# A change to a kernel

A Trainium2 kernel in raw Bass. Each change is traced through the code before it is run; then its result is given, and at the end why.

## The inputs

From the reference program:

~~~python
kernel_name = 'mk_macaron_d1_jaxref_r4_bab598'
_drawn_inputs = setup_inputs
def setup_inputs(seed: int=0):
    np.random.seed(seed)
    _w = jnp.asarray
    def _L0_attn_setup():
        import jax, jax.numpy as jnp
        import numpy as np
        import math
        HIDDEN = 512
        NUM_HEADS = 16
        HEAD_SIZE = HIDDEN // NUM_HEADS
        BATCH = 2
        SEQ = 512
        key = jax.random.key(seed)
        k_x, k_wq, k_bq, k_wo, k_bo = jax.random.split(key, 5)
        scale_in = 1.0 / math.sqrt(HIDDEN)
        return {'x': jax.random.normal(k_x, (BATCH, SEQ, HIDDEN), dtype=jnp.float32), 'Wqkv': jax.random.normal(k_wq, (HIDDEN, 3 * HIDDEN), dtype=jnp.float32) * scale_in, 'bqkv': jax.random.normal(k_bq, (3 * HIDDEN,), dtype=jnp.float32) * 0.01, 'Wo': jax.random.normal(k_wo, (HIDDEN, HIDDEN), dtype=jnp.float32) * scale_in, 'bo': jax.random.normal(k_bo, (HIDDEN,), dtype=jnp.float32) * 0.01}
    _L0_attn_in = _L0_attn_setup()
    def _L0_ffn_setup():
        import jax, jax.numpy as jnp
        import numpy as np
        B, S, D_IN, D_OUT = (4, 512, 512, 512)
        EPS = 1e-10
        key = jax.random.key(seed)
        kx, kw, kb = jax.random.split(key, 3)
        x = jax.random.normal(kx, (B, S, D_IN), dtype=jnp.float32)
        weight = jax.random.normal(kw, (D_OUT, D_IN), dtype=jnp.float32) * 0.02
        bias = jax.random.normal(kb, (D_OUT,), dtype=jnp.float32) * 0.02
        return {'x': x, 'weight': weight, 'bias': bias}
    _L0_ffn_in = _L0_ffn_setup()
    _d = {'L0_attn_x': _L0_attn_in['x'], 'L0_attn_Wqkv': _L0_attn_in['Wqkv'], 'L0_attn_bqkv': _L0_attn_in['bqkv'], 'L0_attn_Wo': _L0_attn_in['Wo'], 'L0_attn_bo': _L0_attn_in['bo'], 'L0_ffn_weight': _L0_ffn_in['weight'], 'L0_ffn_bias': _L0_ffn_in['bias']}
    _x0 = _d['L0_attn_x']
    _d['L0_attn_x'] = jax.random.normal(jax.random.fold_in(jax.random.key(seed), 1), (4, 1024, 512), dtype=_x0.dtype)
    del _x0
    return _d
def setup_inputs(seed=0):
    import zlib
    import numpy as np
    out = dict(_drawn_inputs(seed))
    spreads = {}
    factors = {'L0_attn_bqkv': 5.845, 'L0_attn_bo': 5.996}
    for name, (base, spread) in spreads.items():
        noise = np.random.default_rng([zlib.crc32(name.encode()), seed]).standard_normal(out[name].shape)
        drawn = base * np.exp(spread * noise) if base else spread * noise
        out[name] = jnp.asarray(drawn.astype(out[name].dtype))
    for name, factor in factors.items():
        out[name] = (out[name] * factor).astype(out[name].dtype)
    return out
~~~

## The kernel

This version passes the check below. Parts that the changes do not touch are left out, as marked.

~~~python
from contextlib import ExitStack
import concourse.bass as bass
from concourse import mybir
F32 = mybir.dt.float32
F32R = mybir.dt.float32r
BF16 = mybir.dt.bfloat16
ALU = mybir.AluOpType
ACT = mybir.ActivationFunctionType
AX = mybir.AxisListType.X
P = 128
B, S, D = 4, 1024, 512
HEADS, HD = 16, 32
TILES = S // P
KC = D // P
GROUPS = HEADS // 4
CW = 512
CHUNKS = S // CW
QPC = CW // P
SCALE = float(HD) ** -0.5
EPS_LN = 1e-5
EPS_FFN = 1e-10
NEG = -1e30
KQ = 3 * HD
HI, LO = 0, 1
K_, Q_ = 0, 1
W_COLUMN = {K_: D, Q_: 0}
RING = 4
STEPS = QPC + 2 * QPC
def step_of(i):
    c, kb = (0, i) if i < QPC else (1, i - QPC)
    return c, kb, max(0, P * kb - CW * c)
def diagonal(i):
    c, kb, _ = step_of(i)
    return kb >= QPC * c
def maxima(g, c):
    return [("A", g, h, QPC * c + r, kc) for h in range(4) for r in range(QPC) for kc in range(c + 1)]
def pieces(g):
    return [("P", g, K_, 0), ("P", g, Q_, 0), ("P", g, K_, 1), ("P", g, Q_, 1)]
AHEAD = 24
AHEAD_0 = 24
def share(work, n, i):
    part = work[len(work) * i // n:len(work) * (i + 1) // n]
    return part[:(len(part) + 1) // 2], part[(len(part) + 1) // 2:]
# ... lines 44 to 57 left out
def norm_parts(g, i):
    if i <= QPC:
        return 2 * g - 1, [i - 1] if g and i else []
    per = 2 if g + 1 == GROUPS else 1
    return 2 * g, [n for n in range(per * (i - QPC - 1), per * (i - QPC)) if n < 4]
# ... lines 63 to 91 left out
SLOTS = between()
EARLY = (0, 1, 2, 3)
FIRST_SLOT = 4
LAST_NORM = FIRST_SLOT + 1
ENDING = ("O", "T3", "F2")
OUT_SPLITS = {(2, 3): [0], (2, 5): [1], (2, 6): [2], (2, 7): [3], (2, 9): [4], (3, 5): [5], (3, 7): [6]}
class Order:
    def __init__(self, uses, slots, before, split_before):
        self.slots, self.before, self.split_before = slots, before, split_before
        self.uses = uses
        self.at = {u: n for n, u in enumerate(uses)}
        self.split = {u: n for n, u in enumerate([u for u in uses if u[0] in ("T1", "T2", "T3", "P", "M")])}
        assert len(self.at) == len(uses)
    def next(self, q):
        return self.slots[q + 1] if q + 1 < len(self.slots) else []
def flat(slots):
    return [u for s in slots for u in s]
SETUP_USES = 6
GROUP_USES = [u for g in range(GROUPS) for i in range(STEPS) for part in filler(g, i) for u in part]
HEAD = Order(flat([[u for u in s if u[0] not in ENDING] for s in SLOTS[FIRST_SLOT:]]),
             [[u for u in s if u[0] not in ENDING] for s in SLOTS], SETUP_USES, 0)
_BASE, _SPLIT = SETUP_USES + len(HEAD.uses), len(HEAD.split)
BODY = Order(GROUP_USES + flat(SLOTS[FIRST_SLOT:]), SLOTS, _BASE, _SPLIT)
TAIL = Order(GROUP_USES + flat([[u for u in s if u[0] in ENDING] for s in SLOTS[FIRST_SLOT:]]),
             [[u for u in s if u[0] in ENDING] for s in SLOTS], _BASE, _SPLIT)
R, NSPLIT = len(BODY.uses), len(BODY.split)
assert R % RING == 0
NEXT_W = [("WV", k) for k in range(KC)] + [("QK", g, j) for g in (0, 1) for j in (K_, Q_)]
WCHUNKS = [("QK", g, j) for g in (2, 3) for j in (K_, Q_)] + [("WO", g) for g in range(KC)] + NEXT_W
W, FIRST_W = len(WCHUNKS), len(NEXT_W)
WAT = {w: FIRST_W + n for n, w in enumerate(WCHUNKS)}
_P0 = [q for q, s in enumerate(SLOTS) if pieces(0)[-1] in s][0]
SPLIT_SLOTS = {4: NEXT_W[0], 5: NEXT_W[1], 6: NEXT_W[2], 7: NEXT_W[3], 8: NEXT_W[4], 9: NEXT_W[5],
               _P0 + 1: NEXT_W[6], _P0 + 2: NEXT_W[7]}
SPLIT_STEPS = {(0, 4): WCHUNKS[0], (0, 5): WCHUNKS[1], (1, 4): WCHUNKS[2], (1, 5): WCHUNKS[3],
               (3, 0): WCHUNKS[4], (3, 1): WCHUNKS[5], (3, 3): WCHUNKS[6], (3, 4): WCHUNKS[7]}
LOAD_SLOTS = {4: NEXT_W[2], 5: NEXT_W[3], 6: NEXT_W[4], 7: NEXT_W[5], 8: NEXT_W[6], 9: NEXT_W[7]}
LOAD_STEPS = {(0, 1): WCHUNKS[0], (0, 2): WCHUNKS[1], (1, 1): WCHUNKS[2], (1, 2): WCHUNKS[3],
              (2, 1): WCHUNKS[4], (2, 2): WCHUNKS[5], (3, 0): WCHUNKS[6], (3, 3): WCHUNKS[7],
              (3, 5): NEXT_W[0], (3, 6): NEXT_W[1]}
NS = 4 * STEPS * GROUPS
NSTEP = STEPS * GROUPS
NDIAG = 2 * QPC * GROUPS
NCH = CHUNKS * GROUPS
def macaron_kernel(nc, x, wqkv, bqkv, wo, bo, wf, bf, out):
    with ExitStack() as ctx:
        def sb(name, shape, dt=F32):
            return ctx.enter_context(nc.sbuf_tensor(name, shape, dt))
        def sem(name):
            return ctx.enter_context(nc.semaphore(name))
        xt = sb("xt", [P, TILES, D])
# ... lines 143 to 148 left out
        v = sb("v", [P, TILES, D])
        nat = sb("nat", [P, 2, 2, CW], F32R)
        kst = [sb(f"kst{n}", [P, CHUNKS, 4, CW], F32R) for n in range(2)]
        qst = [sb(f"qst{n}", [P, CHUNKS, 4, CW], F32R) for n in range(2)]
        prob = sb("prob", [P, 2, 4, CW])
        o32 = sb("o32", [P, 4, CW])
        rec = sb("rec", [P, CW])
        junk = sb("junk", [P, 2, CW], BF16)
        mask = sb("mask", [P, CW], BF16)
        ident = sb("ident", [P, P])
        ones = sb("ones", [P, P])
# ... lines 160 to 164 left out
        mv = sb("mv", [P, 3, TILES, 2])
        ve = sb("ve", [P, 3, TILES])
        rstd = sb("rstd", [P, 3, TILES])
        nmr = sb("nmr", [P, 3, TILES])
        mst = sb("mst", [P, 3, 4 * QPC])
        mcol = sb("mcol", [P, 4 * QPC])
        mrow = sb("mrow", [4 * QPC, 2, 2, P], F32R)
        scr = nc.dram_tensor("stack_scratch", [2, CHUNKS, 2, HD, 4, CW], F32, kind="Internal").ap()
        wvT, woT = qst[1], qst[0]
        bank = [ctx.enter_context(nc.psum_tensor(f"bank{n}", [P, CW], F32)) for n in range(8)]
        sbank, accv, accs = bank[4:6], bank[6], bank[7]
        ring_full, ring_free = sem("ring_full"), sem("ring_free")
        hi_done = sem("hi_done")
        s_full, s_exp = sem("s_full"), sem("s_exp")
        masked, step_used = sem("masked"), sem("step_used")
        acc_free = sem("acc_free")
        rec_done, norm_done = sem("rec_done"), sem("norm_done")
        o_hi, o_split = sem("o_hi"), sem("o_split")
        w_hi, w_split = sem("w_hi"), sem("w_split")
        st_done = [sem(f"st_done{n}") for n in range(3)]
        mv_done = [sem(f"mv_done{n}") for n in range(3)]
        ve_done = [sem(f"ve_done{n}") for n in range(3)]
        rs_done = [sem(f"rs_done{n}") for n in range(3)]
        nm_done = [sem(f"nm_done{n}") for n in range(3)]
        hn_done = [sem(f"hn_done{n}") for n in range(3)]
        xb_done = [sem(f"xb_done{n}") for n in range(3)]
        mcol_done = sem("mcol_done")
        x_in = [sem(f"x_in{t}") for t in range(TILES)]
        x_out = [sem(f"x_out{t}") for t in range(TILES)]
        staged = [sem(f"staged{n}") for n in range(2)]
        scr_in = sem("scr_in")
        stk_in = [[sem(f"stk_in{j}{c}") for c in range(CHUNKS)] for j in range(2)]
        mrow_in = [sem(f"mrow_in{c}") for c in range(CHUNKS)]
        set_wf, set_wo, set_b = sem("set_wf"), sem("set_wo"), sem("set_b")
        set_pool, set_dve = sem("set_pool"), sem("set_dve")
        def used(o, b, u):
            return (0 if o is HEAD else b * R) + (o.before + o.at[u] + 1)
        def started(b):
            return b * R + BODY.before
        def split(o, b, u):
            return (0 if o is HEAD else b * NSPLIT) + (o.split_before + o.split[u] + 1)
        def ring(o, u):
            return bank[(o.before + o.at[u]) % RING][:, :]
        def tile(b, t):
            return b * TILES + (t + 1)
        def exps(b, n):
            return b * NS + (n + 3)
        def stepped(b, n):
            return b * NSTEP + (n + 3)
        def evacuated(b, n):
            return b * NCH + (n + 2)
        def normed(b, n):
            return b * NCH + (n + 2)
        def out_split(b, n):
            return b * NCH + (n + 5)
        def wsplit(o, b, w):
            return NEXT_W.index(w) + 1 if o is HEAD else b * W + (WAT[w] + 1)
        def group(b, g, per):
            return b * (GROUPS * per) + per * (g + 1)
        def source(w):
            if w[0] == "QK":
                at = W_COLUMN[w[2]] + P * w[1]
                return wqkv[:, at:at + P].rearrange("(k p) n -> p k n", p=P)
            if w[0] == "WO":
                return wo[P * w[1]:P * w[1] + P, :]
            return wqkv[P * w[1]:P * w[1] + P, 2 * D:3 * D]
        def target(w, part):
            if w[0] == "QK":
                return wqk[:, part, w[2], :, :].rearrange("p k n -> p (k n)")
            return (woT if w[0] == "WO" else wvT)[:, part, w[1], :]
        def stage_as(w, n):
            return stage[:, n, :].rearrange("p (k n) -> p k n", k=KC) if w[0] == "QK" else stage[:, n, :]
        def blocks(o, u):
            return ring(o, u).rearrange("p (k n) -> p k n", k=KC)
        def bias_of(j, g):
            return bqk[:, KC * (j == K_) + g:KC * (j == K_) + g + 1]
# ... lines 241 to 243 left out
        def _(sp):
# ... lines 245 to 252 left out
            def load_weights(o, b, w):
                n = wsplit(o, b, w) - 1
                slot = (NEXT_W.index(w) if o is HEAD else WAT[w]) % 2
                if o is not HEAD or NEXT_W.index(w) >= 2:
                    sp.wait_ge(w_split, n - 1)
                sp.dma_start(stage_as(w, slot), source(w)).then_inc(staged[slot], 16)
            def stack(o, b, u, first_free):
# ... lines 260 to 269 left out
                n = pieces(g).index(u)
                sp.wait_ge(scr_in, nb * (GROUPS * 128) + (128 * g + 32 * (n + 1)))
                both = lay.rearrange("l r h n -> (l r) h n")
                dst = (kst, qst)[j][g % 2]
                pair, single = ((0, 2 * HD), (2 * HD, KQ)) if j == K_ else ((HD, KQ), (0, HD))
                sp.dma_start(dst[pair[0]:pair[1], c, :, :].bitcast(F32), both).then_inc(stk_in[j][c], 16)
                sp.dma_start(dst[single[0]:single[1], c, :, :].bitcast(F32), both[0:HD]).then_inc(stk_in[j][c], 16)
            def rows(o, b, u):
                _, g, c = u
                sp.wait_ge(ring_free, used(o, b, u))
                for part in (HI, LO):
                    row = KQ + part
                    sp.dma_start(qst[g % 2][row:row + 1, c, :, :].rearrange("p h n -> p (h n)").bitcast(F32),
                                 mrow[:, c, part, :].bitcast(F32)).then_inc(mrow_in[c], 16)
            def event(o, b, u):
                if u[0] == "P":
                    stack(o, b, u, b * NS + 4 * STEPS * (u[1] - 1) if u[1] >= 2 else None)
                elif u[0] == "M":
                    rows(o, b, u)
                elif u[0] == "F2":
                    t = u[1]
                    sp.wait_ge(ring_free, used(o, b, u))
                    sp.sem_inc(sp_past, 1)
                    sp.dma_start(out[b, P * t:P * t + P, :], xt[:, t, :]).then_inc(x_out[t], 16)
            def slot(o, b, q):
                if o is BODY and q:
                    for u in o.slots[q - 1]:
                        if u[0] == "F2":
                            t = u[1]
                            sp.wait_ge(x_out[t], b * 16 + 16)
                            sp.sem_inc(sp_past, 1)
                            sp.dma_start(xt[:, t, :], x[b + 1, P * t:P * t + P, :]).then_inc(x_in[t], 16)
                for u in o.slots[q]:
                    event(o, b, u)
                if o is not TAIL and q in LOAD_SLOTS:
                    load_weights(o, b, LOAD_SLOTS[q])
            def sequence(o, b):
                for g in range(GROUPS):
                    for i in range(STEPS):
                        if g == GROUPS - 1 and i >= STEPS - FIRST_SLOT:
                            slot(o, b, i - STEPS + FIRST_SLOT)
                        else:
                            for part in filler(g, i):
                                for u in part:
                                    event(o, b, u)
                        if (g, i) in LOAD_STEPS and not (o is TAIL and LOAD_STEPS[g, i] in NEXT_W):
                            load_weights(o, b, LOAD_STEPS[g, i])
                for q in range(FIRST_SLOT, len(SLOTS)):
                    slot(o, b, q)
            for w in NEXT_W[0:2]:
                load_weights(HEAD, -1, w)
            for q in range(FIRST_SLOT, len(SLOTS)):
                slot(HEAD, -1, q)
            with sp.Fori(0, B - 1) as b:
                sequence(BODY, b)
            sequence(TAIL, B - 1)
            for t in range(TILES):
                sp.wait_ge(x_out[t], 16 * B)
        @block.gpsimd
        def _(pool):
            nc.gpsimd.memset(ident[:, :], 0.0).then_inc(set_pool, 1)
            nc.gpsimd.memset(mask[:, :], 0.0).then_inc(set_pool, 1)
            nc.gpsimd.memset(ones[:, :], 1.0).then_inc(set_pool, 1)
            nc.gpsimd.memset(small[:, 4:5], -0.5).then_inc(set_pool, 1)
            pool.wait_ge(set_pool, 4)
            nc.gpsimd.affine_select(out=ident[:, :], in_=ident[:, :], compare_op=ALU.not_equal, fill=1.0, base=0,
                                    pattern=[[-1, P]], channel_multiplier=1).then_inc(set_pool, 1)
            nc.gpsimd.affine_select(out=mask[:, CW - P:CW], in_=mask[:, CW - P:CW], compare_op=ALU.is_ge, fill=NEG,
                                    base=0, pattern=[[-1, P]], channel_multiplier=1).then_inc(set_pool, 1)
            pool.wait_ge(set_pool, 6)
            pool.wait_ge(set_b, 48)
            nc.gpsimd.tensor_scalar(hb[:, :], hb[:, :], 0.5, 0.0, ALU.mult, ALU.add).then_inc(o_split, 4)
            pool.wait_ge(o_split, 4)
            def weights(o, b, w):
                slot = (NEXT_W.index(w) if o is HEAD else WAT[w]) % 2
                pool.wait_ge(w_hi, wsplit(o, b, w))
                nc.gpsimd.tensor_tensor(target(w, LO), stage[:, slot, :], target(w, HI).bitcast(F32), ALU.subtract)\
                    .then_inc(w_split, 1)
            def rsqrt(b, l, t):
                pool.wait_ge(mv_done[l], tile(b, t))
                pool.sem_inc(pool_past, 1)
                nc.gpsimd.tensor_scalar(ve[:, l, t:t + 1], mv[:, l, t, 1:2], 1.0, EPS_LN, ALU.mult, ALU.add)\
                    .then_inc(ve_done[l], 1)
                pool.wait_ge(ve_done[l], tile(b, t))
                nc.gpsimd.tensor_tensor(rstd[:, l, t:t + 1], ve[:, l, t:t + 1], small[:, 4:5], ALU.pow)\
                    .then_inc(rs_done[l], 1)
            def add_bias(b, l, t):
                pool.wait_ge(hn_done[l], tile(b, t))
                nc.gpsimd.tensor_tensor(xt[:, t, :], xt[:, t, :], (bo2 if l == 1 else hb)[:, :], ALU.add)\
                    .then_inc(xb_done[l], 1)
            def split_output(b, n):
                g, c = n // CHUNKS, n % CHUNKS
                hi, lo = (hT[:, part, g, CW * c:CW * c + CW] for part in (HI, LO))
                pool.wait_ge(o_hi, b * NCH + (n + 1))
                nc.gpsimd.tensor_tensor(lo, o32[:, n % 4, :], hi.bitcast(F32), ALU.subtract).then_inc(o_split, 1)
            def step(b, g, i):
                if diagonal(i):
                    n = STEPS * g + i
                    off = step_of(i)[2]
                    pool.wait_ge(s_exp, exps(b, 4 * n + 3))
                    part = prob[:, n % 2, :, off:off + P]
                    pool.sem_inc(pool_past, 1)
                    nc.gpsimd.affine_select(out=part, in_=part, compare_op=ALU.is_ge, fill=0.0, base=0,
                                            pattern=[[0, 4], [1, P]], channel_multiplier=-1).then_inc(masked, 1)
            def slot(o, b, q):
                now, after = o.slots[q], o.next(q)
                for kind, t in [u for u in now if u[0] in ("F1", "O")]:
                    rsqrt(*((b + 1, 1) if kind == "F1" else (b, 2)), t)
                for t in [u[1] for u in after if u[0] == "T1"]:
                    rsqrt(b + 1, 0, t)
                for kind, t in [u for u in now if u[0] in ("T1", "T2", "T3")]:
                    l = int(kind[1]) - 1
                    add_bias(b if l == 2 else b + 1, l, t)
                if o is not TAIL and q in SPLIT_SLOTS:
                    weights(o, b, SPLIT_SLOTS[q])
                if q == LAST_NORM and o is not HEAD:
                    split_output(b, 7)
            def sequence(o, b):
                for g in range(GROUPS):
                    for i in range(STEPS):
                        step(b, g, i)
                        for n in OUT_SPLITS.get((g, i), []):
                            split_output(b, n)
                        if (g, i) in SPLIT_STEPS:
                            weights(o, b, SPLIT_STEPS[g, i])
                        if g == GROUPS - 1 and i >= STEPS - FIRST_SLOT:
                            slot(o, b, i - STEPS + FIRST_SLOT)
                for q in range(FIRST_SLOT, len(SLOTS)):
                    slot(o, b, q)
            for q in range(FIRST_SLOT, len(SLOTS)):
                slot(HEAD, -1, q)
            with pool.Fori(0, B - 1) as b:
                sequence(BODY, b)
            sequence(TAIL, B - 1)
        @block.vector
        def _(dve):
            def filled(n):
                return dve.wait_ge(ring_full, n)
            wn, wt = prob[:, 0, :, :], prob[:, 1, :, :]
            dve.wait_ge(set_wf, 16)
            nc.vector.tensor_reduce(small[:, 0:1], wn.rearrange("p k n -> p (k n)"), AX, ALU.add,
                                    apply_absolute_value=True).then_inc(set_dve, 1)
            filled(1)
            nc.vector.tensor_scalar(small[:, 1:2], bank[0][:, 0:1], 1.0 / (D * D), None, ALU.mult).then_inc(ring_free, 1)
            dve.wait_ge(ring_free, 1)
            nc.vector.tensor_scalar(small[:, 2:3], small[:, 1:2], EPS_FFN, 0.5, ALU.add, ALU.mult).then_inc(set_dve, 1)
            nc.vector.tensor_scalar(small[:, 5:6], small[:, 1:2], 0.5, None, ALU.mult).then_inc(set_dve, 1)
            dve.wait_ge(set_dve, 3)
            nc.vector.tensor_scalar(small[:, 3:4], small[:, 2:3], -1.0, None, ALU.mult).then_inc(set_dve, 1)
            dve.wait_ge(set_dve, 4)
            flat = [a.rearrange("p k n -> p (k n)") for a in (wn, wt)]
            nc.vector.tensor_scalar(flat[1], flat[0], small[:, 3:4], None, ALU.is_lt).then_inc(set_dve, 1)
            dve.wait_ge(set_dve, 5)
            nc.vector.scalar_tensor_tensor(flat[1], flat[0], small[:, 2:3], flat[1], ALU.is_gt, ALU.subtract)\
                .then_inc(set_dve, 1)
            dve.wait_ge(set_b, 48)
            dve.wait_ge(set_pool, 6)
            for k in range(KC):
                nc.vector.tensor_scalar(o32[:, 0, P * k:P * k + P], ones[:, :], bqk[:, 2 * KC + k:2 * KC + k + 1], None,
                                        ALU.mult).then_inc(set_dve, 1)
            for n in range(2):
                nc.vector.memset(kst[n][KQ:KQ + 2, :, :, :].bitcast(F32), 1.0).then_inc(set_dve, 1)
            nc.vector.memset(rec[:, :], 0.0).then_inc(norm_done, 1)
            dve.wait_ge(norm_done, 1)
            for k in range(KC):
                filled(2 + k)
                nc.vector.tensor_copy(wfT[:, k, :], bank[(1 + k) % RING][:, :]).then_inc(ring_free, 1)
            filled(6)
            nc.vector.tensor_tensor(bo2[:, :], bank[5 % RING][:, :], bo2[:, :], ALU.add).then_inc(ring_free, 1)
            def stats(o, run, b, l, t):
                if l == 0:
                    dve.wait_ge(x_in[t], b * 16 + 16)
                else:
                    dve.wait_ge(ring_free, used(o, run, (("F1", "O")[l - 1], t)))
                s = st6[:, l, t % 2, :]
                nc.vector.bn_stats(s, xt[:, t, :]).then_inc(st_done[l], 1)
                dve.wait_ge(st_done[l], tile(b, t))
                dve.sem_inc(dve_past, 1)
                nc.vector.bn_aggr(mv[:, l, t, :], s).then_inc(mv_done[l], 1)
            def shift(b, l, t):
                dve.wait_ge(rs_done[l], tile(b, t))
                nc.vector.scalar_tensor_tensor(nmr[:, l, t:t + 1], mv[:, l, t, 0:1], -1.0, rstd[:, l, t:t + 1],
                                               ALU.mult, ALU.mult).then_inc(nm_done[l], 1)
            def low(o, b, u, dst, src, hi, first=None):
                dve.wait_ge(hi_done, split(o, b, u))
                if first is None:
                    i = nc.vector.tensor_tensor(dst, src, hi.bitcast(F32), ALU.subtract)
                else:
                    i = nc.vector.scalar_tensor_tensor(dst, src, first[0], hi.bitcast(F32), first[1], ALU.subtract)
                i.then_inc(ring_free, 1)
            def residual(o, b, u, nb, l):
                t = u[1]
                dve.wait_ge(ring_full, used(o, b, u))
                dve.wait_ge(xb_done[l], tile(nb, t))
                if l == 1:
                    nc.vector.tensor_tensor(xt[:, t, :], ring(o, u), xt[:, t, :], ALU.add).then_inc(ring_free, 1)
                else:
                    nc.vector.scalar_tensor_tensor(xt[:, t, :], ring(o, u), small[:, 5:6], xt[:, t, :],
                                                   ALU.mult, ALU.add).then_inc(ring_free, 1)
            def maximum(o, b, u):
# ... lines 470 to 473 left out
                if kc < c:
                    nc.vector.tensor_reduce(mst[:, 1, at:at + 1], ring(o, u), AX, ALU.max).then_inc(ring_free, 1)
                else:
                    n = P * (r + 1)
# ... lines 478 to 482 left out
                if u == maxima(g, 1)[-1]:
                    dve.wait_ge(ring_free, used(o, b, u))
                    nc.vector.tensor_tensor(mcol[:, :], mst[:, 1, :], mst[:, 2, :], ALU.max).then_inc(mcol_done, 1)
            def invert(b, n, part):
                if part == 0:
                    dve.wait_ge(acc_free, evacuated(b, n))
                at = slice(P * part, P * part + P)
                nc.vector.reciprocal(rec[:, at], rec[:, at]).then_inc(rec_done, 1)
            def normalise(b, n):
                dve.wait_ge(rec_done, b * (4 * NCH) + 4 * (n + 1))
                nc.vector.tensor_tensor(o32[:, n % 4, :], o32[:, n % 4, :], rec[:, :], ALU.mult).then_inc(norm_done, 1)
            def use(o, b, u):
                if u[0] == "A":
                    maximum(o, b, u)
                elif u[0] == "V":
                    dve.wait_ge(ring_full, used(o, b, u))
                    nc.vector.tensor_copy(v[:, u[1], :], ring(o, u)).then_inc(ring_free, 1)
                elif u[0] == "P":
                    _, g, j, c = u
                    low(o, b, u, nat[:, j, LO, :], ring(o, u), nat[:, j, HI, :], (bias_of(j, g), ALU.add))
                elif u[0] == "M":
                    c = u[2]
                    low(o, b, u, mrow[:, c, LO, :], ring(o, u)[0:4 * QPC, 0:P], mrow[:, c, HI, :], (-1.0, ALU.mult))
                elif u[0] == "T2":
                    at = slice(P * u[1], P * u[1] + P)
                    low(o, b, u, hT[:, LO, :, at], blocks(o, u), hT[:, HI, :, at])
                elif u[0] in ("T1", "T3"):
                    which = (u[0] == "T3") * 1
                    low(o, b, u, hts[:, which, LO, :, :], blocks(o, u), hts[:, which, HI, :, :])
                else:
                    residual(o, b, u, *{"F1": (b + 1, 0), "O": (b, 1), "F2": (b, 2)}[u[0]])
            def slot(o, b, q):
                parts = list(range(2 * (q - FIRST_SLOT), min(2 * (q - FIRST_SLOT) + 2, 4))) if q >= FIRST_SLOT else []
                if o is HEAD:
                    parts = []
                for u in o.slots[q]:
                    use(o, b, u)
                    if u[0] == "F1":
                        stats(o, b, b + 1, 1, u[1])
                    if u[0] == "O":
                        stats(o, b, b, 2, u[1])
                    if parts and parts[0] % 2 == 0:
                        invert(b, NCH - 1, parts.pop(0))
                for part in parts:
                    invert(b, NCH - 1, part)
                if parts and q == LAST_NORM:
                    normalise(b, NCH - 1)
                after = [u[1] for u in o.next(q) if u[0] == "T1"]
                for t in after:
                    stats(o, b, b + 1, 0, t)
                for kind, t in [u for u in o.slots[q] if u[0] in ("F1", "O")]:
                    shift(*((b + 1, 1) if kind == "F1" else (b, 2)), t)
                for t in after:
                    shift(b + 1, 0, t)
            def sequence(o, b):
                for n in range(NSTEP):
                    g, i = n // STEPS, n % STEPS
                    if g == GROUPS - 1 and i >= STEPS - FIRST_SLOT:
                        slot(o, b, i - STEPS + FIRST_SLOT)
                        continue
                    first, second = filler(g, i)
                    for u in first:
                        use(o, b, u)
                    chunk, parts = norm_parts(g, i)
                    for part in parts:
                        invert(b, chunk, part)
                    for u in second:
                        use(o, b, u)
                    if 3 in parts:
                        normalise(b, chunk)
                for q in range(FIRST_SLOT, len(SLOTS)):
                    slot(o, b, q)
            for q in range(FIRST_SLOT, len(SLOTS)):
                slot(HEAD, -1, q)
            with dve.Fori(0, B - 1) as b:
                sequence(BODY, b)
            sequence(TAIL, B - 1)
        @block.scalar
        def _(act):
            act.wait_ge(set_pool, 6)
            nc.scalar.activation(small[:, 6:7], ones[:, 0:1], ACT.Exp).then_inc(s_exp, 2)
            nc.scalar.activation(small[:, 7:8], ones[:, 0:1], ACT.Identity).then_inc(acc_free, 1)
            act.wait_ge(set_b, 48)
            def normal(b, l, t):
                act.wait_ge(nm_done[l], tile(b, t))
                nc.scalar.activation(hn[:, l, :], xt[:, t, :], ACT.Identity, bias=nmr[:, l, t:t + 1],
                                     scale=rstd[:, l, t:t + 1]).then_inc(hn_done[l], 1)
            def high(o, b, u):
                kind = u[0]
                act.wait_ge(ring_full, used(o, b, u))
                if kind == "P":
                    _, g, j, c = u
                    n = pieces(g).index(u)
                    if g or n >= 2:
                        nb = b if g else b + 1
                        act.wait_ge(scr_in, nb * (GROUPS * 128) + (128 * g + 32 * (n - 1)))
                    i = nc.scalar.activation(nat[:, j, HI, :], ring(o, u), ACT.Identity, bias=bias_of(j, g))
                elif kind == "M":
                    i = nc.scalar.activation(mrow[:, u[2], HI, :], ring(o, u)[0:4 * QPC, 0:P], ACT.Identity, scale=-1.0)
                elif kind == "T2":
                    i = nc.scalar.activation(hT[:, HI, :, P * u[1]:P * u[1] + P], blocks(o, u), ACT.Identity)
                else:
                    i = nc.scalar.activation(hts[:, (kind == "T3") * 1, HI, :, :], blocks(o, u), ACT.Identity)
                i.then_inc(hi_done, 1)
            def evacuate(b, n):
                act.wait_ge(step_used, stepped(b, n // 2 * STEPS + (QPC - 1, STEPS - 1)[n % 2]))
                act.wait_ge(norm_done, normed(b, n - 1))
                nc.scalar.activation(rec[:, :], accs[:, :], ACT.Identity)
                act.wait_ge(o_split, out_split(b, n - 4))
                nc.scalar.activation(o32[:, n % 4, :], accv[:, :], ACT.Identity).then_inc(acc_free, 1)
            def high_weights(o, b, w):
                n = NEXT_W.index(w) if o is HEAD else WAT[w]
                slot = n % 2
                act.wait_ge(staged[slot], (0 if o is HEAD else b * (W * 8)) + 16 * (n // 2 + 1))
                nc.scalar.activation(target(w, HI), stage[:, slot, :], ACT.Identity).then_inc(w_hi, 1)
            def high_output(b, n):
                g, c = n // CHUNKS, n % CHUNKS
                act.wait_ge(norm_done, normed(b, n))
                nc.scalar.activation(hT[:, HI, g, CW * c:CW * c + CW], o32[:, n % 4, :], ACT.Identity).then_inc(o_hi, 1)
            def slot(o, b, q):
                for u in o.slots[q]:
                    if u in o.split:
                        high(o, b, u)
                for kind, t in [u for u in o.next(q) if u[0] in ("T1", "T2", "T3")]:
                    l = int(kind[1]) - 1
                    normal(b if l == 2 else b + 1, l, t)
                if q == LAST_NORM and o is not HEAD:
                    high_output(b, NCH - 1)
                if o is not TAIL and q in SPLIT_SLOTS:
                    if q == FIRST_SLOT and o is BODY:
                        act.wait_ge(s_full, b * NS + NS)
                    if q == _P0 + 1:
                        act.wait_ge(ring_full, used(o, b, pieces(0)[-1]))
                    high_weights(o, b, SPLIT_SLOTS[q])
            def sequence(o, b):
                for n in range(NSTEP):
                    g, i = n // STEPS, n % STEPS
                    off = step_of(i)[2]
                    act.wait_ge(step_used, stepped(b, n - 2))
                    for h in range(4):
                        act.wait_ge(s_full, b * NS + (4 * n + h + 1))
                        nc.scalar.activation(prob[:, n % 2, h, off:CW], sbank[h % 2][:, off:CW], ACT.Exp, scale=SCALE)\
                            .then_inc(s_exp, 1)
# ... lines 626 to 636 left out
                    for m in OUT_SPLITS.get((g, i), []):
                        if m == 0:
                            act.wait_ge(ring_full, used(o, b, pieces(3)[-1]))
                        high_output(b, m)
                    if (g, i) in SPLIT_STEPS:
                        if i == 4 and g < 2:
                            act.wait_ge(ring_full, used(o, b, pieces(g + 1)[-1]))
                        if i == 0 and g == 3:
                            act.wait_ge(s_full, b * NS + 3 * 4 * STEPS)
                        high_weights(o, b, SPLIT_STEPS[g, i])
                evacuate(b, NCH - 1)
                for q in range(FIRST_SLOT, len(SLOTS)):
                    slot(o, b, q)
            for q in range(FIRST_SLOT, len(SLOTS)):
                slot(HEAD, -1, q)
            with act.Fori(0, B - 1) as b:
                sequence(BODY, b)
            sequence(TAIL, B - 1)
        @block.tensor
        def _(pe):
            pe.wait_ge(set_pool, 6)
            pe.wait_ge(set_dve, 1)
            nc.tensor.matmul(bank[0][:, 0:1], ones[:, :], small[:, 0:1], start=True, stop=True).then_inc(ring_full, 1)
            pe.wait_ge(set_dve, 6)
            for k in range(KC):
                if k == KC - 1:
                    pe.wait_ge(ring_free, 1)
                for o in range(KC):
                    t = nc.tensor.transpose(bank[(1 + k) % RING][:, P * o:P * o + P], prob[:, 1, o, P * k:P * k + P],
                                            ident[:, :])
                t.then_inc(ring_full, 1)
            pe.wait_ge(set_dve, 6 + KC)
            pe.wait_ge(set_wo, 16)
            pe.wait_ge(ring_free, 2)
            for k in range(KC):
                m = nc.tensor.matmul(bank[5 % RING][:, :], o32[:, 0, P * k:P * k + P], v[:, k, :], start=(k == 0),
                                     stop=(k == KC - 1))
                if k == 0:
                    m.then_inc(step_used, 2)
            m.then_inc(ring_full, 1)
            def products(o, u, left, right, chunks=range(KC)):
                terms = [(k, x, y) for k in chunks for x, y in ((HI, HI), (LO, HI), (HI, LO))]
                for n, (k, x, y) in enumerate(terms):
                    m = nc.tensor.matmul(ring(o, u)[:, :], left(x, k), right(y, k), start=(k == 0 and n == 0),
                                         stop=(k == KC - 1 and n == len(terms) - 1))
                if KC - 1 in chunks:
                    m.then_inc(ring_full, 1)
            def output(o, b, u, groups):
                t = u[1]
                if groups[0] == 0:
                    pe.wait_ge(ring_free, used(o, b, u) - RING)
                pe.wait_ge(w_split, wsplit(o, b, ("WO", groups[-1])))
                pe.wait_ge(o_split, out_split(b, CHUNKS * groups[-1] + t // QPC))
                products(o, u, lambda x, k: hT[:, x, k, P * t:P * t + P], lambda y, k: woT[:, y, k, :], groups)
            def use(o, b, u):
                kind = u[0]
                if kind == "O":
                    output(o, b, u, [GROUPS - 1] if u[1] in EARLY else list(range(GROUPS)))
                    return
                pe.wait_ge(ring_free, used(o, b, u) - RING)
                if kind in ("T1", "T2", "T3"):
                    l, t = int(kind[1]) - 1, u[1]
                    pe.wait_ge(hn_done[l], tile(b if l == 2 else b + 1, t))
                    for k in range(KC):
                        m = nc.tensor.transpose(ring(o, u)[:, P * k:P * k + P], hn[:, l, P * k:P * k + P],
                                                ident[:, :])
                    m.then_inc(ring_full, 1)
                elif kind in ("F1", "F2"):
                    t = u[1]
                    pe.wait_ge(ring_free, used(o, b, ("T" + ("1" if kind == "F1" else "3"), t)))
                    for k in range(KC):
                        for part in (HI, LO):
                            m = nc.tensor.matmul(ring(o, u)[:, :], hts[:, (kind == "F2") * 1, part, k, :], wfT[:, k, :],
                                                 start=(k == 0 and part == HI), stop=(k == KC - 1 and part == LO))
                    m.then_inc(ring_full, 1)
                elif kind == "V":
                    t = u[1]
                    pe.wait_ge(ring_free, used(o, b, ("T2", t)))
                    pe.wait_ge(w_split, wsplit(o, b, ("WV", KC - 1)))
                    products(o, u, lambda x, k: hT[:, x, k, P * t:P * t + P], lambda y, k: wvT[:, y, k, :])
                elif kind == "P":
                    _, g, j, c = u
                    if g == 0:
                        pe.wait_ge(ring_free, used(o, b, ("T2", QPC * c + QPC - 1)))
                        pe.wait_ge(w_split, wsplit(o, b, ("QK", g, j)))
                    elif g == 1:
                        pe.wait_ge(w_split, b * W + FIRST_W)
                    else:
                        pe.wait_ge(w_split, wsplit(o, b, ("QK", g, j)))
                    products(o, u, lambda x, k: wqk[:, x, j, k, :], lambda y, k: hT[:, y, k, CW * c:CW * c + CW])
                elif kind == "A":
                    _, g, h, qb, kc = u
                    c, r = qb // QPC, qb % QPC
                    if h == 0 and r == 0 and kc == 0:
                        nb = b if g else b + 1
                        pe.wait_ge(stk_in[K_][c], group(nb, g, 32))
                        pe.wait_ge(stk_in[Q_][c], group(nb, g, 32))
                    n = CW if kc < c else max(2 * P, P * (r + 1))
                    nc.tensor.matmul(ring(o, u)[:, 0:n], qst[g % 2][0:KQ, c, h, P * r:P * r + P],
                                     kst[g % 2][0:KQ, kc, h, 0:n], start=True, stop=True).then_inc(ring_full, 1)
                elif kind == "M":
                    _, g, c = u
                    if c == 0:
                        pe.wait_ge(ring_free, used(o, b, maxima(g, 0)[-1]))
                    else:
                        pe.wait_ge(mcol_done, b * GROUPS + (g + 1))
                    nc.tensor.transpose(ring(o, u)[0:4 * QPC, 0:P], mst[:, 0, :] if c == 0 else mcol[:, :], ident[:, :])\
                        .then_inc(ring_full, 1)
            def scores(b, n, h):
                g, i = n // STEPS, n % STEPS
                c, kb, off = step_of(i)
                off = min(off, 2 * P)
                if h == 0 and kb == 0:
                    pe.wait_ge(mrow_in[c], group(b, g, 32))
                pe.wait_ge(s_exp, exps(b, 4 * n + h - 2))
                nc.tensor.matmul(sbank[h % 2][:, off:CW], kst[g % 2][0:KQ + 2, kb // QPC, h, P * (kb % QPC):P * (kb % QPC) + P],
                                 qst[g % 2][0:KQ + 2, c, h, off:CW], start=True, stop=True).then_inc(s_full, 1)
            def values(b, n):
                g, i = n // STEPS, n % STEPS
                c, kb, off = step_of(i)
                if kb == 0:
                    pe.wait_ge(acc_free, evacuated(b, 2 * g + c - 1))
                if n == 0:
                    pe.wait_ge(ring_free, started(b))
                if diagonal(i):
                    pe.wait_ge(masked, b * NDIAG + (2 * QPC * g + i % QPC + (QPC if c else 0) + 1))
                else:
                    pe.wait_ge(s_exp, exps(b, 4 * n + 3))
                for h in range(4):
                    nc.tensor.matmul(accv[HD * h:HD * h + HD, off:CW], v[:, kb, P * g + HD * h:P * g + HD * h + HD],
                                     prob[:, n % 2, h, off:CW], start=(kb == 0), stop=(kb == QPC * (c + 1) - 1))
            def sums(b, n):
                c, kb, off = step_of(n % STEPS)
                for h in range(4):
                    m = nc.tensor.matmul(accs[HD * h:HD * h + HD, off:CW], ones[:, 0:HD], prob[:, n % 2, h, off:CW],
                                         start=(kb == 0), stop=(kb == QPC * (c + 1) - 1))
                m.then_inc(step_used, 1)
            def sequence(o, b):
                for n in range(NSTEP):
                    g, i = n // STEPS, n % STEPS
                    first, second = filler(g, i)
                    if g == GROUPS - 1 and i >= STEPS - FIRST_SLOT:
                        first, second = o.slots[i - STEPS + FIRST_SLOT], []
                    scores(b, n, 0)
                    scores(b, n, 1)
                    for u in first:
                        use(o, b, u)
                    if g == GROUPS - 1 and i - 4 in EARLY:
                        output(o, b, ("O", i - 4), list(range(GROUPS - 1)))
                    if n:
                        values(b, n - 1)
                    scores(b, n, 2)
                    scores(b, n, 3)
                    for u in second:
                        use(o, b, u)
                    if n:
                        sums(b, n - 1)
                values(b, NSTEP - 1)
                sums(b, NSTEP - 1)
                for q in range(FIRST_SLOT, len(SLOTS)):
                    for u in o.slots[q]:
                        use(o, b, u)
            for q in range(FIRST_SLOT, len(SLOTS)):
                for u in HEAD.slots[q]:
                    use(HEAD, -1, u)
            with pe.Fori(0, B - 1) as b:
                sequence(BODY, b)
            sequence(TAIL, B - 1)
_INS = ["L0_attn_x", "L0_attn_Wqkv", "L0_attn_bqkv", "L0_attn_Wo", "L0_attn_bo", "L0_ffn_weight", "L0_ffn_bias"]
_OUTS = [((4, 1024, 512), "float32")]
def kernel(**inputs):
# ... lines 808 to 813 left out
    for name in _INS:
        a = _np.ascontiguousarray(inputs[name])
        arrays[f"in_{name}_dram"] = a
        args.append(nc.dram_tensor(f"in_{name}_dram", a.shape, _mybir.dt.from_np(a.dtype), kind="ExternalInput").ap())
    for i, (shape, dtype) in enumerate(_OUTS):
        dt = _mybir.dt.from_np(_np.dtype(dtype))
        args.append(nc.dram_tensor(f"out_{i}_dram", shape, dt, kind="ExternalOutput").ap())
# ... lines 821 to 825 left out
~~~

## The check

Each version is built for the chip and then run in the instruction-level simulator with its race detector on. The run must end, and the outputs must be finite and agree with the reference within bounds. A version can fail by a data race, a semaphore race, a deadlock, NaN or inf, wrong values, a read of memory that it has not written, or a refusal by the build. The simulator fills memory that was never written with NaN and refuses most reads of bytes that still belong to an earlier tile.

## Change 1, to the kernel above

~~~diff
--- before.py
+++ after.py
@@ -124,7 +124,7 @@
 SPLIT_SLOTS = {4: NEXT_W[0], 5: NEXT_W[1], 6: NEXT_W[2], 7: NEXT_W[3], 8: NEXT_W[4], 9: NEXT_W[5],
                _P0 + 1: NEXT_W[6], _P0 + 2: NEXT_W[7]}
 SPLIT_STEPS = {(0, 4): WCHUNKS[0], (0, 5): WCHUNKS[1], (1, 4): WCHUNKS[2], (1, 5): WCHUNKS[3],
-               (3, 0): WCHUNKS[4], (3, 1): WCHUNKS[5], (3, 3): WCHUNKS[6], (3, 4): WCHUNKS[7]}
+               (3, 0): WCHUNKS[4], (3, 1): WCHUNKS[5], (3, 2): WCHUNKS[6], (3, 4): WCHUNKS[7]}
 LOAD_SLOTS = {4: NEXT_W[2], 5: NEXT_W[3], 6: NEXT_W[4], 7: NEXT_W[5], 8: NEXT_W[6], 9: NEXT_W[7]}
 LOAD_STEPS = {(0, 1): WCHUNKS[0], (0, 2): WCHUNKS[1], (1, 1): WCHUNKS[2], (1, 2): WCHUNKS[3],
               (2, 1): WCHUNKS[4], (2, 2): WCHUNKS[5], (3, 0): WCHUNKS[6], (3, 3): WCHUNKS[7],
@@ -177,7 +177,8 @@
         hi_done = sem("hi_done")
         s_full, s_exp = sem("s_full"), sem("s_exp")
         masked, step_used = sem("masked"), sem("step_used")
-        acc_free = sem("acc_free")
+        value_done = sem("value_done")
+        accv_free, acc_free = sem("accv_free"), sem("acc_free")
         rec_done, norm_done = sem("rec_done"), sem("norm_done")
         o_hi, o_split = sem("o_hi"), sem("o_split")
         w_hi, w_split = sem("w_hi"), sem("w_split")
@@ -337,6 +338,9 @@
             nc.gpsimd.affine_select(out=mask[:, CW - P:CW], in_=mask[:, CW - P:CW], compare_op=ALU.is_ge, fill=NEG,
                                     base=0, pattern=[[-1, P]], channel_multiplier=1).then_inc(set_pool, 1)
             pool.wait_ge(set_pool, 6)
+            for n in range(2):
+                nc.gpsimd.memset(kst[n][KQ:KQ + 2, :, :, :].bitcast(F32), 1.0).then_inc(set_pool, 1)
+            pool.wait_ge(set_pool, 8)
             pool.wait_ge(set_b, 48)
             nc.gpsimd.tensor_scalar(hb[:, :], hb[:, :], 0.5, 0.0, ALU.mult, ALU.add).then_inc(o_split, 4)
             pool.wait_ge(o_split, 4)
@@ -427,8 +431,6 @@
             for k in range(KC):
                 nc.vector.tensor_scalar(o32[:, 0, P * k:P * k + P], ones[:, :], bqk[:, 2 * KC + k:2 * KC + k + 1], None,
                                         ALU.mult).then_inc(set_dve, 1)
-            for n in range(2):
-                nc.vector.memset(kst[n][KQ:KQ + 2, :, :, :].bitcast(F32), 1.0).then_inc(set_dve, 1)
             nc.vector.memset(rec[:, :], 0.0).then_inc(norm_done, 1)
             dve.wait_ge(norm_done, 1)
             for k in range(KC):
@@ -512,20 +514,19 @@
                 else:
                     residual(o, b, u, *{"F1": (b + 1, 0), "O": (b, 1), "F2": (b, 2)}[u[0]])
             def slot(o, b, q):
-                parts = list(range(2 * (q - FIRST_SLOT), min(2 * (q - FIRST_SLOT) + 2, 4))) if q >= FIRST_SLOT else []
-                if o is HEAD:
-                    parts = []
+                parts = [2 * (q - FIRST_SLOT), 2 * (q - FIRST_SLOT) + 1] \
+                    if o is not HEAD and FIRST_SLOT <= q <= LAST_NORM else []
                 for u in o.slots[q]:
                     use(o, b, u)
                     if u[0] == "F1":
                         stats(o, b, b + 1, 1, u[1])
                     if u[0] == "O":
                         stats(o, b, b, 2, u[1])
-                    if parts and parts[0] % 2 == 0:
+                    if len(parts) == 2:
                         invert(b, NCH - 1, parts.pop(0))
                 for part in parts:
                     invert(b, NCH - 1, part)
-                if parts and q == LAST_NORM:
+                if o is not HEAD and q == LAST_NORM:
                     normalise(b, NCH - 1)
                 after = [u[1] for u in o.next(q) if u[0] == "T1"]
                 for t in after:
@@ -585,11 +586,12 @@
                     i = nc.scalar.activation(hts[:, (kind == "T3") * 1, HI, :, :], blocks(o, u), ACT.Identity)
                 i.then_inc(hi_done, 1)
             def evacuate(b, n):
+                act.wait_ge(o_split, out_split(b, n - 4))
+                act.wait_ge(value_done, stepped(b, n // 2 * STEPS + (QPC - 1, STEPS - 1)[n % 2]) - 2)
+                nc.scalar.activation(o32[:, n % 4, :], accv[:, :], ACT.Identity).then_inc(accv_free, 1)
                 act.wait_ge(step_used, stepped(b, n // 2 * STEPS + (QPC - 1, STEPS - 1)[n % 2]))
                 act.wait_ge(norm_done, normed(b, n - 1))
-                nc.scalar.activation(rec[:, :], accs[:, :], ACT.Identity)
-                act.wait_ge(o_split, out_split(b, n - 4))
-                nc.scalar.activation(o32[:, n % 4, :], accv[:, :], ACT.Identity).then_inc(acc_free, 1)
+                nc.scalar.activation(rec[:, :], accs[:, :], ACT.Identity).then_inc(acc_free, 1)
             def high_weights(o, b, w):
                 n = NEXT_W.index(w) if o is HEAD else WAT[w]
                 slot = n % 2
@@ -665,6 +667,7 @@
                     t = nc.tensor.transpose(bank[(1 + k) % RING][:, P * o:P * o + P], prob[:, 1, o, P * k:P * k + P],
                                             ident[:, :])
                 t.then_inc(ring_full, 1)
+            pe.wait_ge(set_pool, 8)
             pe.wait_ge(set_dve, 6 + KC)
             pe.wait_ge(set_wo, 16)
             pe.wait_ge(ring_free, 2)
@@ -754,8 +757,8 @@
             def values(b, n):
                 g, i = n // STEPS, n % STEPS
                 c, kb, off = step_of(i)
-                if kb == 0:
-                    pe.wait_ge(acc_free, evacuated(b, 2 * g + c - 1))
+                if kb == 0 and n:
+                    pe.wait_ge(accv_free, evacuated(b, 2 * g + c - 1) - 1)
                 if n == 0:
                     pe.wait_ge(ring_free, started(b))
                 if diagonal(i):
@@ -763,10 +766,14 @@
                 else:
                     pe.wait_ge(s_exp, exps(b, 4 * n + 3))
                 for h in range(4):
-                    nc.tensor.matmul(accv[HD * h:HD * h + HD, off:CW], v[:, kb, P * g + HD * h:P * g + HD * h + HD],
+                    m = nc.tensor.matmul(accv[HD * h:HD * h + HD, off:CW], v[:, kb, P * g + HD * h:P * g + HD * h + HD],
                                      prob[:, n % 2, h, off:CW], start=(kb == 0), stop=(kb == QPC * (c + 1) - 1))
+                m.then_inc(value_done, 1)
             def sums(b, n):
-                c, kb, off = step_of(n % STEPS)
+                g, i = n // STEPS, n % STEPS
+                c, kb, off = step_of(i)
+                if kb == 0 and n:
+                    pe.wait_ge(acc_free, evacuated(b, 2 * g + c - 1))
                 for h in range(4):
                     m = nc.tensor.matmul(accs[HD * h:HD * h + HD, off:CW], ones[:, 0:HD], prob[:, n % 2, h, off:CW],
                                          start=(kb == 0), stop=(kb == QPC * (c + 1) - 1))
@@ -781,8 +788,8 @@
                     scores(b, n, 1)
                     for u in first:
                         use(o, b, u)
-                    if g == GROUPS - 1 and i - 4 in EARLY:
-                        output(o, b, ("O", i - 4), list(range(GROUPS - 1)))
+                    if g == GROUPS - 1 and i - 3 in EARLY:
+                        output(o, b, ("O", i - 3), list(range(GROUPS - 1)))
                     if n:
                         values(b, n - 1)
                     scores(b, n, 2)
~~~

### Trace

1. The hunks, in order.
- `SPLIT_STEPS`: the split of `WCHUNKS[6]` = ("WO", 2) moves from step (3,3) to (3,2); touches `staged`, `w_hi`, `w_split`, `stage`, `woT` = `qst[0]`.
- New semaphores `value_done`, `accv_free`.
- GpSimd: two memsets of `kst[n][96:98]`, `set_pool` reaches 8.
- VectorE: the same memsets are removed, two `set_dve` increments fewer.
- VectorE `slot`: `parts` is rewritten; touches `rec`, `rec_done`, `norm_done`.
- `evacuate`: `accv` (bank 6) to `o32` now comes first, on `value_done`, and increments `accv_free`; `accs` (bank 7) to `rec` comes second and increments `acc_free`.
- TensorE setup waits for `set_pool` 8.
- `values` waits on `accv_free`, not at n = 0, and increments `value_done`; `sums` waits on `acc_free`, not at n = 0.
- The early `output` calls move from i = 4..7 to i = 3..6 of group 3.

2. The memsets. `kst` is SBUF, legal for GpSimd. `pool.wait_ge(set_pool, 6)` precedes them, so value 6 is still met only by the first six increments. Value 8 is the total. `scores` reads `kst[..][0:KQ + 2]` after `pe.wait_ge(set_pool, 8)`, so the rows are written first. `set_dve` now totals 6 + 4 = 10, exactly the `6 + KC` that TensorE waits for, met only when all four `o32` writes complete.

3. VectorE `slot`. At q = 4 both forms give [0, 1], at q = 5 both give [2, 3]; at q = 6 the old `range(4, 4)` is empty, as is the new list. `len(parts) == 2` pops once, as the parity test did. The rewrite is equivalent.

4. The weight split at (3,2). STEPS = 12, W = 16, FIRST_W = 8, WAT[WO2] = 14, slot 0. ScalarE waits for `staged[0]` at b·128 + 128. SP loads WO2 at (3,0) after `w_split` ≥ 13, the split of WO0, made at (3,0) by ScalarE and GpSimd. WO1 is split at (3,1), so `w_hi` still counts 13, 14, 15, 16 in order. The write into `qst[0]` follows `act.wait_ge(s_full, b * NS + 3 * 4 * STEPS)` = 144, all scores of group 2. Whether an SP event ahead of that load waits on later work depends on `filler`, which is left out.

5. The early `output`. At (3,3) it waits for `w_split` ≥ 15 and `o_split` ≥ `out_split(b, 4)` = 9. Chunk 4 is split at (2,9), giving 4 + 5 = 9. ScalarE splits WO2 after its exps of step 38; the wait before them, `step_used` ≥ stepped(36), is met in TensorE iteration 37, and `s_full` for step 38 in iteration 38. GpSimd reaches `weights` at (3,2) after `step`, which needs only `s_exp` for step 38. All lie before TensorE iteration 39, so no cycle shows. The ring wait `used - RING` depends on left-out `filler` and `between`.

6. Counts in the new `evacuate`. `value_done` has no setup increment, so values(m) makes it b·48 + m + 1. `stepped(b, m) - 2` = b·48 + m + 1, a match; chunk 0 waits for 4 (step 3), chunk 7 for 48 (step 47). `accv_free` after evacuate(k) is b·8 + k + 1, and `evacuated(b, k) - 1` is the same. `acc_free` starts at 1, so evacuate(k) gives b·8 + k + 2 = `evacuated(b, k)`. Within a batch, values(4) waits for `accv_free` 1 and sums(4) for `acc_free` 2. The calls of `evacuate` inside the steps are left out; every new wait concerns work the old `step_used` wait already implied, apart from the position of `o_split`, which both copies already needed before `acc_free` rose.

7. Is `o32` complete when `normalise` reads it? The chain is `invert` part 0 waiting on `acc_free`, then `rec_done`. `acc_free` now sits on the `rec` copy, which is issued after the `o32` copy. The Trainium skill page "PSUM — Partial Sum Buffer" calls the ScalarE queue strict FIFO and states that an attached increment fires at completion of its instruction. The Trainium skill does not say that this certifies the earlier instruction's write. The order is likely and no failure is shown; it stays a lesser doubt.

8. The write of `o32[:, n % 4]` no longer follows `norm_done` for chunk n − 1. That slot's last users belong to chunk n − 4, and `o_split` ≥ `out_split(b, n - 4)` follows `split_output`, `o_hi` and `norm_done` for that chunk. For n = 0..3 in batch 0 the wait is 1..4, met by the setup increment of 4. At setup TensorE reads `o32[:, 0]`, before values(3) on the same engine, and `value_done` 4 covers it.

9. The removed wait at n = 0: is `values(b, 0)`, writing bank 6 with `start=True`, ordered after `evacuate(b - 1, 7)` reads bank 6? It waits `pe.wait_ge(ring_free, started(b))`, the count of every ring use of batch b − 1, all incremented by VectorE in program order. The full "O" uses wait for `o_split` ≥ `out_split(b, 6 + t // 4)`, chunk 7 for t ≥ 4. The chain runs: `split_output(7)` needs `o_hi`, `high_output(7)` needs `norm_done`, `normalise(7)` needs `rec_done`, `invert` needs `acc_free` = evacuated(b − 1, 7). TensorE itself passes that `o_split` wait in ("O", 4..7) of batch b − 1, so its later `sums(b, 0)` into bank 7 follows the `accs` read. `o_split` for chunk 7 also follows the GpSimd read of `o32[:, 3]`, after `normalise`, so the `accv` read is covered under the same condition as step 7.

10. Batch 0 at n = 0: banks 6 and 7 have no earlier reader. The dropped wait `acc_free` ≥ 1 was met by the setup activation that writes `small[:, 7:8]`, which `values` does not read.

11. Bank conflicts. ScalarE now reads bank 6 while TensorE runs `sums` into bank 7, a different bank. It then reads bank 7 after `step_used`, while values of the next chunk may write bank 6. The next `sums` is held by `acc_free`, the next `values` by `accv_free`.

12. Semaphore ambiguity. `value_done` has one source, matmuls, which the Trainium skill page "TensorE: Matmul & The Clock Gate" states complete in program order, so the increment on h = 3 covers all four. `accv_free` has one source. `acc_free` is first awaited at 2, needing both increments.

13. Weighing. Every count matches, and no certain fault appears in the printed lines. The riskiest new access is the first `values` and `sums` of batches 1 to 3 into banks 6 and 7, closed by `pe.wait_ge(o_split, out_split(b, CHUNKS * groups[-1] + t // QPC))` in the previous batch. The remaining doubts are the same-engine ordering of step 7 and the unseen ring order of step 5. The version is expected to pass.

Verdict before the run: it passes the check (chance of passing: 66 in 100).

### Result

The version passed the check.

## Why change 1 passed

A near version failed with a data race:

~~~text
RaceCondition: Serialization hazard (Pool instruction with Q7 core 6 writing SBUF partitions 96-111 then Pool instruction with Q7 core 0 writing SBUF partitions 96-111): the earlier instruction is Pool instruction #11 and engine Pool is only synchronized with Pool instructions through #8 when the current instruction issues; two Q7 cores both reading, or both writing, the same 16 SBUF partitions at the same time can corrupt data and hang the Pool engine (seen on trn2 hardware). Make the Pool engine wait for the earlier instruction's completion before it issues the current one.
Earlier instruction:
[cut]
~~~

From that version to this one:

~~~diff
--- before.py
+++ after.py
@@ -338,4 +338,5 @@
             nc.gpsimd.affine_select(out=mask[:, CW - P:CW], in_=mask[:, CW - P:CW], compare_op=ALU.is_ge, fill=NEG,
                                     base=0, pattern=[[-1, P]], channel_multiplier=1).then_inc(set_pool, 1)
+            pool.wait_ge(set_pool, 6)
             for n in range(2):
                 nc.gpsimd.memset(kst[n][KQ:KQ + 2, :, :, :].bitcast(F32), 1.0).then_inc(set_pool, 1)
~~~

The most fragile place was the move of the `kst[n][KQ:KQ + 2, :, :, :]` memsets to GpSimd. KQ = 96, and Q7 cores are counted from the operand's start partition, so core 0 handles partitions 96-111 there. The two `affine_select` calls just before, on `ident` and `mask`, start at partition 0, where core 6 writes 96-111.

The deciding rule comes from the message: two cores must not write the same 16 partitions at once, and here the tensors differ. The Trainium skill page "GPSIMD Engine Reference" adds that consecutive Pool instructions are no barrier between cores.

`pool.wait_ge(set_pool, 6)` holds the memsets until four memsets and both `affine_select` calls complete. The near version lacks it, and its message shows core 6 and then core 0 on 96-111, with instruction #11 not covered by a synchronisation through #8. The text is cut, but the printed code narrows the pair: the `kst` memsets are the only Pool instructions that start at partition 96, and the two `affine_select` calls are the only earlier ones that `pool.wait_ge(set_pool, 4)` does not cover.

The two `kst` memsets share a start partition and so a core, and `pool.wait_ge(set_pool, 8)` precedes the next Pool instruction. In the original kernel the memsets ran on VectorE. The hazard is real on trn2; a chip run of either version is not run.

The trace in hindsight. One clause of step 6 is false: in the old `evacuate` only the `o32` copy followed the `o_split` wait, and the `rec` copy was issued before it. The conclusion stands, because `acc_free` sat on the `o32` copy and so already rose after that wait. The counts of steps 5, 6 and 9 carried the forecast. Step 2 quoted the deciding line, `pool.wait_ge(set_pool, 6)`, but used it only to show that the value 6 is unambiguous. It did not test which Q7 core serves partitions 96-97 against the preceding `affine_select` calls, so step 13 ranked another access as riskiest.

Steps 4, 5 and 6 rested partly on left-out lines (`filler`, `between`, the calls of `evacuate`); the run ended without deadlock, which settles those in the simulator. The doubt of step 7, `acc_free` covering the earlier `o32` copy, raised no race in the simulator and stays open for the chip.

To carry over. When an instruction whose operand starts at a non-zero partition is moved to GpSimd, count its Q7 cores from that start and compare with the Pool instructions before and after it. Where a different core writes the same 16 partitions, even in another tensor, check that a wait on the earlier instruction's completion stands between them.
